# A change to a kernel

A Trainium2 kernel in raw Bass. Each change is traced through the code before it is run; then its result is given, and at the end why.

## The inputs

From the reference program:

~~~python
kernel_name = 'mk_adaln_ffn_d1_seqx_r2_87f809'
~~~

The reference program's inputs, by name, type and shape:

~~~text
x: float32 [32, 128, 2048]
cond_128: float32 [32, 128]
fside_S_0: float32 [128]
L0_cond_weight: float32 [128, 32, 9]
L0_cond_c_weight: float32 [128, 128]
L0_ffn_W_base: float32 [2048, 2048]
L0_ffn_b_base: float32 [2048]
L0_ffn_lora_A: float32 [16, 8, 2048]
L0_ffn_lora_B: float32 [16, 2048, 8]
L0_ffn_router_W: float32 [16, 2048]
L0_ffn_router_b: float32 [16]
L0_ffn_domain_prior: float32 [16]
L0_ffn_active: int32 [4]
~~~

## The kernel

This version passes the check below. Parts that the changes do not touch are left out, as marked.

~~~python
from contextlib import ExitStack
import concourse.bass as bass
from concourse import mybir
ALU = mybir.AluOpType
ACT = mybir.ActivationFunctionType
AX = mybir.AxisListType
F32 = mybir.dt.float32
F16 = mybir.dt.float16
BF16 = mybir.dt.bfloat16
I32 = mybir.dt.int32
ABSMAX = bass.bass_isa.ReduceOp.absmax
P = 128
N = 32
L = 2048
O = 2048
G = 4
CG = 32
K = 9
R = 4
M = L // R
TAP = K + R - 1
OC = 512
NOC = O // OC
KB = L // P
MB = M // P
E = 16
EA = 4
RK = 8
ZR = EA * RK
ZC = ZR + EA
SCALING = 16.0 / 8.0
EPS = 1e-12
EXPONENT = 0x7F800000
TOP = 2.0 ** 13
UNTOP = 2.0 ** -14
FLOOR = 2.0 ** -40
LAG = 4
# ... lines 38 to 44 stand in the diff
            return ctx.enter_context(nc.sbuf_tensor(name, shape, dt))
        def sem(name):
            return ctx.enter_context(nc.semaphore(name))
        W16 = sb("W16", [P, (NOC * KB + LAG) * 2 * OC], F16)
# ... lines 49 to 51 left out
        hs = sb("hs", [P, 2, OC], F32)
        h16 = sb("h16", [P, 2, 2, KB, P], F16)
        T16 = sb("T16", [P, 2, G, TAP * CG], F16)
        A16 = sb("A16", [P, KB, 2 * ZC], F16)
        Bs = sb("Bs", [P, 2, O], BF16)
# ... lines 57 to 59 left out
        identb = sb("identb", [P, P], BF16)
        zcat = sb("zcat", [P, 2, 2 * P], BF16)
        zT = sb("zT", [P, 2, 2 * P], BF16)
        sc = sb("sc", [P, 2, 8], F32)
# ... lines 64 to 71 stand in the diff
        zs = sb("zs", [P, 2 * ZC], F32)
        zr = sb("zr", [P, 2, ZR], F32)
        sm = sb("sm", [P, 24], F32)
        sel = sb("sel", [P, ZR], F32)
        selb = sb("selb", [P, ZR], BF16)
        selr = sb("selr", [P, EA], F32)
        acti = sb("acti", [P, EA], I32)
        part = sb("part", [P, 1], I32)
# ... lines 80 to 83 left out
        bias4 = sb("bias4", [P, EA], F32)
# ... lines 85 to 88 left out
        T32 = h16[:, 1, :, :, :].rearrange("p a k c -> p (a k c)").bitcast(F32)[:, 0:G * TAP * CG].rearrange("p (g c) -> p g c", g=G)
        early = h16[:, 0, :, :, :].rearrange("p a k c -> p (a k c)").bitcast(F32)
        cT_sb = early[:, 0:N]
        cwT_sb = early[:, P:2 * P]
        ctxn = early[0:N, 2 * P:3 * P]
# ... lines 94 to 99 stand in the diff
        AT32 = late[:, 2 * L:2 * L + KB * ZC].rearrange("p (k c) -> p k c", k=KB)
        BP = [late[:, 5 * L // 2 + i * O // 2:5 * L // 2 + (i + 1) * O // 2].bitcast(BF16) for i in range(3)]
        B_raw = xres[:, 1, :]
        B_rest = xres[:, 0, :]
        Y = [ctx.enter_context(nc.psum_tensor(f"Y{i}", [P, OC], F32)) for i in range(NOC)]
        C = [ctx.enter_context(nc.psum_tensor(f"C{i}", [P, OC], F32)) for i in range(2)]
        Z = ctx.enter_context(nc.psum_tensor("Z", [P, OC], F32))
        Z1 = ctx.enter_context(nc.psum_tensor("Z1", [P, OC], F32))
        Q = Z1[:, :].bitcast(BF16)
# ... lines 109 to 114 stand in the diff
        in_b = sem("in_b")
        in_W = [[sem(f"in_W{i}_{q}") for q in range(4)] for i in range(NOC)]
        iotas = sem("iotas")
        padded = sem("padded")
        bs_zeroed = sem("bs_zeroed")
        t_zeroed = sem("t_zeroed")
# ... lines 121 to 125 left out
        bias4_made = sem("bias4_made")
        ctx_made = sem("ctx_made")
        ctx_left = sem("ctx_left")
        ctx_stored = sem("ctx_stored")
        c_max = sem("c_max")
        c_allmax = sem("c_allmax")
        c_scale = sem("c_scale")
        t_hi = sem("t_hi")
        t_lo = sem("t_lo")
        a_picked = sem("a_picked")
        a_left = sem("a_left")
        a_max = sem("a_max")
        a_allmax = sem("a_allmax")
        a_scale = sem("a_scale")
        a_hi = sem("a_hi")
        a_lo = sem("a_lo")
        b_part = sem("b_part")
        b_rest = sem("b_rest")
        bias_part = sem("bias_part")
        bias_rows = sem("bias_rows")
# ... lines 146 to 156 stand in the diff
        x_max = sem("x_max")
        x_allmax = sem("x_allmax")
        max_seen = sem("max_seen")
        scale_step = sem("scale_step")
# ... lines 161 to 166 left out
        h_lo = sem("h_lo")
        z_done = sem("z_done")
        sm_step = sem("sm_step")
# ... lines 170 to 172 left out
        zT_ready = sem("zT_ready")
        y_done = sem("y_done")
        y_free = sem("y_free")
        out_done = sem("out_done")
# ... lines 177 to 188 stand in the diff
                row = ctx_rows[n:n + 1, :] if isinstance(n, int) else ctx_rows[bass.ds(n, 1), :]
                sp.dma_start(ctxb[:, :], row.partition_broadcast(P)).then_inc(c_in, 16)
            def load_x(n):
                sp.wait_ge(x_hi, n)
                sp.wait_ge(x_lo, n)
                sp.dma_start(xf[:, :, :], xc[n]).then_inc(x_in, 16)
                load_ctx(n)
            def load_res(n, b):
                sp.dma_start(xres[:, b, :], xr[n]).then_inc(xr_in[b], 16)
            def load_w(oc):
# ... lines 199 to 213 stand in the diff
            load_x(2)
# ... lines 215 to 221 stand in the diff
                sp.wait_ge(y_free, left + START_Y)
                sp.dma_start(out[t, :, oc * OC:(oc + 1) * OC], xres[:, b, oc * OC:(oc + 1) * OC]).then_inc(out_done, 16)
            for i, (t, oc) in enumerate(FIRST):
                if i == 6:
# ... lines 226 to 228 left out
            sp.wait_ge(out_done, 16 * len(FIRST))
            load_res(2, 0)
            load_res(3, 1)
            def tile(t, b, more_x, more_res):
# ... lines 233 to 238 left out
                if more_res:
                    sp.wait_ge(out_done, 64 * (t + 1))
                    load_res(t + 2, b)
            with sp.Fori(2, N - 4, 2) as t:
                for b in range(2):
                    tile(t + b, b, True, True)
            tile(N - 4, 0, True, True)
            for t in range(N - 3, N):
                tile(t, t % 2, False, t < N - 2)
# ... lines 248 to 253 stand in the diff
            nc.gpsimd.memset(xh[:, :, :, 0:1], 0.0).then_inc(padded, 1)
            nc.gpsimd.memset(xh[:, :, :, M + 1:M + 2], 0.0).then_inc(padded, 1)
            nc.gpsimd.memset(zcat[:, :, :], 0.0).then_inc(padded, 1)
# ... lines 257 to 283 stand in the diff
            act.wait_ge(ctx_made, 1)
            nc.scalar.copy(ctxn, Z[0:N, 0:P]).then_inc(ctx_left, 1)
            act.wait_ge(ctx_left, 1)
            act.dma_start(ctx_rows, ctxn).then_inc(ctx_stored, 16)
            act.wait_ge(prior_ready, 1)
            nc.scalar.activation(rbp[0:E, 2:3], rbp[0:E, 1:2], ACT.Ln).then_inc(log_ready, 1)
            def split_x(n, b):
                act.wait_ge(x_scale, n + 1)
                nc.scalar.activation(xh[:, 0, :, 1:M + 1], xf[:, :, :], ACT.Copy, scale=sc[:, b, 1:2]).then_inc(x_hi, 1)
            def split_h(n, b, mb):
                act.wait_ge(bank_free, 4 * n + mb + 1 + START_C)
                nc.scalar.activation(h16[:, b, 0, 4 * mb:4 * mb + 4, :].rearrange("p k c -> p (k c)"), hs[:, mb % 2, :],
                                     ACT.Copy, scale=sc[:, b, 2:3]).then_inc(h_hi, 1)
# ... lines 297 to 305 stand in the diff
            def copy_zT(t, b, turned):
# ... lines 307 to 350 stand in the diff
                split_h(2, 0, mb)
            split_x(3, 1)
            def tile(t, b, conv, split):
                exp(t)
                if conv:
                    split_h(t + 1, 1 - b, 0)
                    split_h(t + 1, 1 - b, 1)
# ... lines 358 to 366 left out
            tile(N - 2, 0, True, False)
            tile(N - 1, 1, False, False)
        @block.vector
        def _(dve):
            step = [0]
            def link(ins):
# ... lines 373 to 379 stand in the diff
            link(nc.vector.tensor_copy(actf[:, 0, :], acti[:, :]))
            link(nc.vector.tensor_scalar(actf[:, 1, :], actf[:, 0, :], 0.0, float(E), ALU.is_lt, ALU.mult))
            link(nc.vector.tensor_tensor(actf[:, 2, :], actf[:, 0, :], actf[:, 1, :], ALU.add))
            link(nc.vector.tensor_scalar(actf[:, 3, :], actf[:, 2, :], 0.0, float(E - 1), ALU.max, ALU.min))
            dve.wait_ge(iotas, 2)
            link(nc.vector.tensor_scalar(jrow[:, :], actf[:, 3, :], float(RK), None, ALU.mult))
            nc.vector.tensor_copy(iot, ioti)
            link(nc.vector.tensor_copy(pcol[:, :], part[:, :]))
            for j in range(EA):
                ins = nc.vector.tensor_scalar(sel[:, RK * j:RK * j + RK], iot[:, 0:RK], jrow[:, j:j + 1], None, ALU.add)
# ... lines 390 to 393 left out
            nc.vector.tensor_scalar(selr[:, :], actf[:, 3, :], pcol[:, 0:1], None, ALU.is_equal).then_inc(sel_ready, 1)
            dve.wait_ge(in_rb, 32)
            nc.vector.tensor_scalar(rbp[0:E, 1:2], rbp[0:E, 1:2], EPS, None, ALU.add).then_inc(prior_ready, 1)
            def max_x(n):
                dve.wait_ge(x_in, 16 * (n + 1))
                nc.vector.tensor_reduce(amx[:, 0:1], xf[:, :, :], AX.XY, ALU.max, apply_absolute_value=True).then_inc(x_max, 1)
            SCALE_STEPS = 7
            def scale_x(n, b):
                def wait(k):
                    dve.wait_ge(scale_step, SCALE_STEPS * n + k)
                if not (isinstance(n, int) and n == 0):
                    dve.wait_ge(h_lo, 4 * n)
                dve.wait_ge(x_allmax, n + 1)
                nc.vector.tensor_scalar(sc[:, b, 0:1], amx[:, 1:2], FLOOR, None, ALU.max).then_inc(scale_step, 1)
                wait(1)
# ... lines 409 to 421 stand in the diff
                wait(5)
                dve.wait_ge(c_in, 16 * (n + 1))
                nc.vector.tensor_tensor(sc[:, b, 2:3], tmp[:, 4:5], sc[:, b, 3:4], ALU.mult).then_inc(scale_step, 1)
                nc.vector.tensor_scalar(ctxs[:, :], ctxb[:, :], tmp[:, 5:6], None, ALU.mult).then_inc(scale_step, 1)
                wait(7)
                nc.vector.tensor_copy(tmp[:, 6:7], sc[:, b, 2:3]).then_inc(x_scale, 1)
            def split_x(n, b):
                dve.wait_ge(x_hi, n + 1)
                nc.vector.scalar_tensor_tensor(out=xh[:, 1, :, 1:M + 1], in0=xf[:, :, :], scalar=sc[:, b, 1:2],
                                               in1=xh[:, 0, :, 1:M + 1], op0=ALU.mult, op1=ALU.subtract).then_inc(x_lo, 1)
            def stage_h(n, mb):
                if mb >= 2 or not (isinstance(n, int) and n == 0):
                    dve.wait_ge(h_lo, 4 * n + mb - 1)
                dve.wait_ge(conv_done, 4 * n + mb + 1)
                nc.vector.tensor_tensor(hs[:, mb % 2, :].rearrange("p (r g c) -> p r g c", r=R, g=G),
                                        C[mb % 2][:, :].rearrange("p (g r c) -> p r g c", r=R, g=G),
                                        ctxs[:, :].rearrange("p (o g c) -> p o g c", o=1, g=G).to_broadcast([P, R, G, CG]),
                                        ALU.add).then_inc(bank_free, 1)
            def split_h(n, b, mb):
                dve.wait_ge(h_hi, 4 * n + mb + 1)
                nc.vector.scalar_tensor_tensor(out=h16[:, b, 1, 4 * mb:4 * mb + 4, :].rearrange("p k c -> p (k c)"), in0=hs[:, mb % 2, :],
                                               scalar=sc[:, b, 2:3], in1=h16[:, b, 0, 4 * mb:4 * mb + 4, :].rearrange("p k c -> p (k c)"),
                                               op0=ALU.mult, op1=ALU.subtract).then_inc(h_lo, 1)
            def conv_half(n, b, half):
                for mb in (2 * half, 2 * half + 1):
                    stage_h(n, mb)
# ... lines 448 to 468 stand in the diff
                nc.vector.tensor_scalar(wsc[:, oc, 0:1].bitcast(I32), wam[:, oc, 1:2].bitcast(I32), EXPONENT, EXPONENT,
                                        ALU.bitwise_and, ALU.bitwise_xor)
                link(nc.vector.tensor_scalar(wsc[:, oc, 1:2].bitcast(I32), wam[:, oc, 1:2].bitcast(I32), EXPONENT, None,
# ... lines 472 to 497 stand in the diff
            nc.vector.scalar_tensor_tensor(out=T16[:, 1, :, :], in0=T32, scalar=cst[:, 0:1],
# ... lines 499 to 539 stand in the diff
                nc.vector.tensor_tensor(zs[:, 0:ZC], zb[:, 0:ZC], zs[:, ZC:2 * ZC], ALU.add).then_inc(sm_step, 1)
                wait(2)
                nc.vector.scalar_tensor_tensor(out=sm[:, 0:4], in0=zs[:, ZR:ZC], scalar=yinv[:, b, 4:5], in1=bias4[:, :],
                                               op0=ALU.mult, op1=ALU.add).then_inc(sm_step, 1)
                wait(3)
                nc.vector.tensor_reduce(sm[:, 4:5], sm[:, 0:4], AX.X, ALU.max, negate=True).then_inc(sm_step, 1)
# ... lines 546 to 552 stand in the diff
                wait(7)
                def put(at, n, src):
                    return nc.vector.tensor_copy(zcat[:, b, at:at + n * ZR].rearrange("p (n c) -> p n c", n=n),
                                                 src.rearrange("p (o c) -> p o c", o=1).to_broadcast([P, n, ZR]))
                put(0, 3, zr[:, 0, :]).then_inc(sm_step, 1)
                wait(8)
                nc.vector.tensor_tensor(zr[:, 1, :], zr[:, 0, :], zcat[:, b, 0:ZR], ALU.subtract).then_inc(sm_step, 1)
                wait(9)
                put(3 * ZR, 2, zr[:, 1, :]).then_inc(sm_step, 1)
                wait(10)
                nc.vector.tensor_copy(zcat[:, b, 6 * ZR:6 * ZR + 3], sc[:, b, 3:4].to_broadcast([P, 3]))
                nc.vector.tensor_tensor(zcat[:, b, 5 * ZR:6 * ZR], zr[:, 1, :], zcat[:, b, 3 * ZR:4 * ZR], ALU.subtract).then_inc(z_ready, 1)
            def leave(t, b, oc, bank, done):
                dve.wait_ge(y_done, done)
                nc.vector.scalar_tensor_tensor(out=xres[:, b, oc * OC:(oc + 1) * OC], in0=bank[:, :], scalar=yinv[:, b, oc:oc + 1],
                                               in1=xres[:, b, oc * OC:(oc + 1) * OC], op0=ALU.mult, op1=ALU.add).then_inc(y_free, 1)
            def first(i):
                t, oc = FIRST[i]
# ... lines 571 to 586 stand in the diff
            first(5)
            max_x(2)
            link(nc.vector.tensor_copy(yinv[:, 0, 3:4], yinv[:, 0, 5:6]))
            link(nc.vector.tensor_copy(yinv[:, 1, 3:4], yinv[:, 1, 5:6]))
            scale_x(2, 0)
            split_x(2, 0)
            leave(0, 0, 3, FIRST_BANK[0, 3], 7)
# ... lines 594 to 622 left out
        def _(pe):
            def conv(n, mb, free):
                pe.wait_ge(bank_free, free)
                for g in range(G):
                    o = C[mb % 2][:, g * P:(g + 1) * P]
                    for a in range(3):
                        for xp, wp in ((0, 0), (0, 1), (1, 0)):
                            mm = nc.tensor.matmul(o, xh[:, xp, g, mb * P + 2 - a:mb * P + 2 - a + P],
                                                  T16[:, wp, g, a * P:(a + 1) * P],
                                                  start=(a == 0 and xp == 0 and wp == 0), stop=(a == 2 and xp == 1))
                mm.then_inc(conv_done, 1)
            def products(b, oc, bank, fresh=False, zbank=Z):
# ... lines 635 to 641 stand in the diff
                    nc.tensor.matmul(bank[:, :], hh, wslot(oc, kb, 1), start=False, stop=False)
                    if oc == 0:
                        nc.tensor.matmul(zb, hh, A16[:, kb, :], start=first, stop=False)
                    nc.tensor.matmul(bank[:, :], hl, wslot(oc, kb, 0), start=False, stop=False)
                    if oc == 0:
                        mm = nc.tensor.matmul(zb[:, 0:ZC], hl, A16[:, kb, 0:ZC], start=False, stop=last)
                if oc == 0:
                    mm.then_inc(z_done, 1)
            def turn(t, b, ready):
                pe.wait_ge(z_ready, ready)
                for i in range(2):
                    mm = nc.tensor.transpose(Q[:, (2 * b + i) * P:(2 * b + i + 1) * P], zcat[:, b, i * P:(i + 1) * P], identb[:, :])
                mm.then_inc(z_turned, 1)
            def lora(b, oc, bank):
                nc.tensor.matmul(bank[:, :], zT[:, b, 0:P], Bs[:, 0, oc * OC:(oc + 1) * OC], start=False, stop=False)
                nc.tensor.matmul(bank[:, :], zT[:, b, P:2 * P], Bs[:, 1, oc * OC:(oc + 1) * OC], start=False, stop=True).then_inc(y_done, 1)
            pe.wait_ge(in_ctx, 48)
            pe.wait_ge(padded, 1)
            nc.tensor.matmul(Z[0:N, 0:P], cT_sb, cwT_sb, start=True, stop=False)
# ... lines 661 to 670 stand in the diff
            nc.tensor.matmul(Z[:, 0:EA], rpbc, selr[0:E, :], start=True, stop=True).then_inc(bias4_made, 1)
            pe.wait_ge(padded, 3)
            pe.wait_ge(t_lo, 1)
# ... lines 674 to 698 stand in the diff
            turn(1, 1, 2)
            products(1, 1, FIRST_BANK[1, 1])
            pe.wait_ge(zT_ready, 2)
            pe.wait_ge(b_scaled, 2)
            for t, oc in FIRST[0:4]:
                lora(t, oc, FIRST_BANK[t, oc])
            products(0, 2, FIRST_BANK[0, 2], fresh=True)
# ... lines 706 to 720 left out
            def tile(t, b, more):
# ... lines 722 to 724 left out
                pe.wait_ge(h_lo, 4 * (t + 1))
# ... lines 726 to 748 left out
def kernel(**inputs):
# ... lines 750 to 753 left out
    arrays = {
        "xc": i["x"].reshape(N, G, CG, M, R).transpose(0, 4, 2, 1, 3).reshape(N, P, G, M),
        "xr": i["x"],
        "wconv": i["L0_cond_weight"].reshape(G, CG, CG, K)[:, :, :, ::-1].transpose(2, 0, 3, 1).reshape(CG, G, K * CG),
# ... lines 758 to 763 stand in the diff
        "loraB": i["L0_ffn_lora_B"].transpose(0, 2, 1).reshape(E * RK, O),
        "b_base": i["L0_ffn_b_base"].reshape(P, O // P),
        "router_b": i["L0_ffn_router_b"].reshape(E, 1),
        "prior": i["L0_ffn_domain_prior"].reshape(E, 1),
        "active": i["L0_ffn_active"].reshape(1, EA),
# ... lines 769 to 775 left out
~~~

## The check

Each version is built for the chip and then run in the instruction-level simulator with its race detector on. The run must end, and the outputs must be finite and agree with the reference within bounds. A version can fail by a data race, a semaphore race, a deadlock, NaN or inf, wrong values, a read of memory that it has not written, or a refusal by the build. The simulator fills memory that was never written with NaN and refuses most reads of bytes that still belong to an earlier tile.

## Change 1, to the kernel above

~~~diff
--- before.py
+++ after.py
@@ -38,7 +38,10 @@
 START_C = 2
 START_Y = NOC
 SM_STEPS = 10
-def adaln_ffn(nc, xc, xr, wconv, condT, cwT, bias, wt, loraA, routerW, loraB, b_base, router_b, prior, active, out):
+POOL_KB = [3, 6, 9, 12, 15]
+DVE_KB = [kb for kb in range(KB) if kb not in POOL_KB]
+POOL_HALF = 2
+def adaln_ffn(nc, xc, xr, wconv, condT, cwT, bias, cw, wt, loraA, routerW, loraB, b_base, router_b, prior, active, out):
     ctx_rows = nc.dram_tensor("ctx_rows", (N, P), F32).ap()
     with ExitStack() as ctx:
         def sb(name, shape, dt):
@@ -64,8 +67,9 @@
         tmp = sb("tmp", [P, 8], F32)
         yinv = sb("yinv", [P, 2, 8], F32)
         cst = sb("cst", [P, 16], F32)
-        cmx = sb("cmx", [P, 8], F32)
-        wmx = sb("wmx", [P, NOC, 4], F32)
+        cmx = sb("cmx", [P, 16], F32)
+        wmx = sb("wmx", [P, NOC, 2 + KB // 2], F32)
+        junk = sb("junk", [P, 2, OC], BF16)
         wam = sb("wam", [P, NOC, 2], F32)
         wsc = sb("wsc", [P, NOC, 2], F32)
         amx = sb("amx", [P, 2], F32)
@@ -94,6 +98,7 @@
         iot = early[:, 3 * P:4 * P]
         ioti = early[:, 4 * P:5 * P].bitcast(I32)
         rpbc = early[0:E, 5 * P:6 * P]
+        cw_sb = early[:, 6 * P:6 * P + CG * K]
         late = W32[:, ((NOC - 1) * KB + LAG) * OC:(NOC * KB + LAG) * OC]
         A_raw = late[:, 0:L]
         R_raw = late[0:E, L:2 * L]
@@ -109,6 +114,7 @@
         in_act = sem("in_act")
         in_ctx = sem("in_ctx")
         in_T = sem("in_T")
+        in_cw = sem("in_cw")
         in_A = sem("in_A")
         in_B = sem("in_B")
         in_rb = sem("in_rb")
@@ -146,11 +152,15 @@
         b_picked = sem("b_picked")
         b_left = sem("b_left")
         b_scaled = sem("b_scaled")
+        w_sum = sem("w_sum")
+        w_qmax = sem("w_qmax")
         w_max = sem("w_max")
         w_allmax = sem("w_allmax")
         w_scale = sem("w_scale")
         w_hi = sem("w_hi")
         w_lo = sem("w_lo")
+        w_scaled = sem("w_scaled")
+        w_plo = sem("w_plo")
         x_in = sem("x_in")
         c_in = sem("c_in")
         xr_in = [sem("xr_in0"), sem("xr_in1")]
@@ -177,12 +187,18 @@
         block = ctx.enter_context(nc.Block())
         FIRST = [(0, 0), (1, 0), (0, 1), (1, 1), (0, 2), (1, 2), (0, 3), (1, 3)]
         FIRST_BANK = {(0, 0): Y[0], (1, 0): C[0], (0, 1): Y[1], (1, 1): C[1], (0, 2): Y[2], (1, 2): C[0], (0, 3): Y[3], (1, 3): Y[3]}
+        B_BANK = [(Y[2], Y[3]), (Y[1], Z1)]
         def wslot(oc, kb, half):
             at = ((oc * KB + kb) * 2 + half) * OC
             return W16[:, at:at + OC]
         def wraw(oc, kb, n=1):
             at = (oc * KB + kb + LAG) * OC
             return W32[:, at:at + n * OC]
+        def low_wait(eng, oc, kb):
+            if kb in POOL_KB:
+                eng.wait_ge(w_plo, oc * len(POOL_KB) + POOL_KB.index(kb) + 1)
+            else:
+                eng.wait_ge(w_lo, oc * len(DVE_KB) + DVE_KB.index(kb) + 1)
         @block.sync
         def _(sp):
             def load_ctx(n):
@@ -199,15 +215,15 @@
                 for q in range(4):
                     sp.dma_start(wraw(oc, 4 * q, 4), wt[oc, :, q * 4 * OC:(q + 1) * 4 * OC]).then_inc(in_W[oc][q], 16)
             sp.dma_start(xf[:, :, :], xc[0]).then_inc(x_in, 16)
+            sp.dma_start(A_raw, loraA).then_inc(in_A, 16)
             sp.wait_ge(t_zeroed, 1)
             for r in range(R):
                 sp.dma_start(T32[r * CG:(r + 1) * CG, :, r * CG:(r + K) * CG], wconv).then_inc(in_T, 16)
-            sp.dma_start(A_raw, loraA).then_inc(in_A, 16)
-            sp.dma_start(R_raw, routerW).then_inc(in_A, 16)
             sp.wait_ge(ctx_stored, 16)
             load_ctx(0)
+            sp.dma_start(R_raw, routerW).then_inc(in_A, 16)
+            sp.dma_start(B_raw, loraB).then_inc(in_B, 16)
             load_w(0)
-            sp.dma_start(B_raw, loraB).then_inc(in_B, 16)
             load_x(1)
             load_w(1)
             load_w(2)
@@ -215,7 +231,6 @@
             sp.wait_ge(a_lo, 2)
             sp.wait_ge(b_picked, NOC)
             load_w(3)
-            sp.wait_ge(b_rest, 2)
             load_res(0, 0)
             load_res(1, 1)
             def store(t, b, oc, left):
@@ -248,6 +263,7 @@
             sp.wait_ge(out_done, 64 * N)
         @block.gpsimd
         def _(pool):
+            nc.gpsimd.memset(T32, 0.0).then_inc(t_zeroed, 1)
             nc.gpsimd.iota(ioti, [[1, P]], base=0, channel_multiplier=0).then_inc(iotas, 1)
             nc.gpsimd.iota(part[:, :], [[0, 1]], base=0, channel_multiplier=1).then_inc(iotas, 1)
             nc.gpsimd.memset(onesr[:, :], 1.0).then_inc(padded, 1)
@@ -257,27 +273,50 @@
             pool.wait_ge(padded, 4)
             nc.gpsimd.memset(Bs[ZR * 2:P, 1, :], 0.0).then_inc(bs_zeroed, 1)
             pool.wait_ge(bs_zeroed, 1)
+            def low(oc, kbs):
+                for kb in kbs:
+                    pool.wait_ge(w_scaled, oc * len(POOL_KB) + POOL_KB.index(kb) + 1)
+                    nc.gpsimd.tensor_tensor(wslot(oc, kb, 1), wraw(oc, kb), wslot(oc, kb, 0), ALU.subtract).then_inc(w_plo, 1)
+            def all_max(oc):
+                pool.wait_ge(w_max, oc + 1)
+                nc.gpsimd.partition_all_reduce(wam[:, oc, 1:2], wam[:, oc, 0:1], P, ABSMAX).then_inc(w_allmax, 1)
             pool.wait_ge(x_max, 1)
             nc.gpsimd.partition_all_reduce(amx[:, 1:2], amx[:, 0:1], P, ABSMAX).then_inc(x_allmax, 1)
             pool.wait_ge(c_max, 1)
-            nc.gpsimd.partition_all_reduce(cmx[:, 4:6], cmx[:, 0:2], P, ABSMAX).then_inc(c_allmax, 1)
+            nc.gpsimd.partition_all_reduce(cmx[:, 8:11], cmx[:, 0:3], P, ABSMAX).then_inc(c_allmax, 1)
+            pool.wait_ge(c_allmax, 1)
+            pool.wait_ge(b_part, 1)
+            nc.gpsimd.tensor_tensor(B_rest, B_raw, BP[0], ALU.subtract).then_inc(b_rest, 1)
+            pool.wait_ge(b_rest, 1)
             pool.wait_ge(a_max, 1)
-            nc.gpsimd.partition_all_reduce(cmx[:, 6:8], cmx[:, 2:4], P, ABSMAX).then_inc(a_allmax, 1)
+            nc.gpsimd.partition_all_reduce(cmx[:, 11:13], cmx[:, 3:5], P, ABSMAX).then_inc(a_allmax, 1)
+            all_max(0)
+            pool.wait_ge(w_allmax, 1)
+            low(0, POOL_KB[0:POOL_HALF])
+            pool.wait_ge(w_plo, POOL_HALF)
             pool.wait_ge(x_max, 2)
             nc.gpsimd.partition_all_reduce(amx[:, 1:2], amx[:, 0:1], P, ABSMAX).then_inc(x_allmax, 1)
-            for oc in range(NOC):
-                pool.wait_ge(w_max, oc + 1)
-                nc.gpsimd.partition_all_reduce(wam[:, oc, 1:2], wam[:, oc, 0:1], P, ABSMAX).then_inc(w_allmax, 1)
+            pool.wait_ge(x_allmax, 2)
+            low(0, POOL_KB[POOL_HALF:])
+            pool.wait_ge(b_part, 2)
+            nc.gpsimd.tensor_tensor(BP[2], B_rest, BP[1], ALU.subtract).then_inc(b_rest, 1)
+            pool.wait_ge(b_rest, 2)
+            for oc in range(1, NOC):
+                all_max(oc)
+                pool.wait_ge(w_allmax, oc + 1)
+                low(oc, POOL_KB)
+                pool.wait_ge(w_plo, (oc + 1) * len(POOL_KB))
             with pool.Fori(2, N, 1) as n:
                 pool.wait_ge(x_max, n + 1)
                 pool.sem_inc(max_seen, 1)
                 nc.gpsimd.partition_all_reduce(amx[:, 1:2], amx[:, 0:1], P, ABSMAX).then_inc(x_allmax, 1)
         @block.scalar
         def _(act):
+            act.dma_start(acti[:, :], active.partition_broadcast(P)).then_inc(in_act, 16)
             act.dma_start(cT_sb, condT).then_inc(in_ctx, 16)
             act.dma_start(cwT_sb, cwT).then_inc(in_ctx, 16)
             act.dma_start(biasr[:, :], bias).then_inc(in_ctx, 16)
-            act.dma_start(acti[:, :], active.partition_broadcast(P)).then_inc(in_act, 16)
+            act.dma_start(cw_sb, cw).then_inc(in_cw, 16)
             act.dma_start(rbp[0:E, 0:1], router_b).then_inc(in_rb, 16)
             act.dma_start(rbp[0:E, 1:2], prior).then_inc(in_rb, 16)
             act.dma_start(braw[:, 0, :], b_base).then_inc(in_b, 16)
@@ -297,9 +336,26 @@
             def split_w(oc, kbs):
                 act.wait_ge(w_scale, oc + 1)
                 for kb in kbs:
-                    if oc * KB + kb >= LAG:
-                        act.wait_ge(w_lo, oc * KB + kb - LAG + 1)
-                    nc.scalar.activation(wslot(oc, kb, 0), wraw(oc, kb), ACT.Copy, scale=wsc[:, oc, 0:1]).then_inc(w_hi, 1)
+                    if kb in POOL_KB:
+                        nc.scalar.activation(wraw(oc, kb), wraw(oc, kb), ACT.Copy, scale=wsc[:, oc, 0:1]).then_inc(w_scaled, 1)
+                        act.wait_ge(w_scaled, oc * len(POOL_KB) + POOL_KB.index(kb) + 1)
+                    if kb >= LAG:
+                        low_wait(act, oc, kb - LAG)
+                    elif oc:
+                        low_wait(act, oc - 1, KB + kb - LAG)
+                    if kb in POOL_KB:
+                        nc.scalar.copy(wslot(oc, kb, 0), wraw(oc, kb)).then_inc(w_hi, 1)
+                    else:
+                        nc.scalar.activation(wslot(oc, kb, 0), wraw(oc, kb), ACT.Copy, scale=wsc[:, oc, 0:1]).then_inc(w_hi, 1)
+            def sum_w(oc, qs):
+                for q in qs:
+                    act.wait_ge(in_W[oc][q], 16)
+                    for kb in range(4 * q, 4 * q + 4):
+                        n = oc * KB // 2 + kb - KB // 2
+                        if n >= 2:
+                            act.wait_ge(w_sum, n - 1)
+                        nc.scalar.activation(junk[:, n % 2, :], wraw(oc, kb), ACT.Abs,
+                                             accum_out=wmx[:, oc, 2 + kb - KB // 2:3 + kb - KB // 2]).then_inc(w_sum, 1)
             def exp(t):
                 act.wait_ge(sm_step, SM_STEPS * t + 4)
                 nc.scalar.activation(sm[:, 8:12], sm[:, 0:4], ACT.Exp, bias=sm[:, 4:5], accum_out=sm[:, 12:13]).then_inc(sm_exp, 1)
@@ -307,44 +363,53 @@
                 act.wait_ge(z_turned, turned)
                 nc.scalar.copy(zT[:, b, :], Q[:, b * 2 * P:(b + 1) * 2 * P]).then_inc(zT_ready, 1)
             act.wait_ge(c_scale, 1)
+            act.wait_ge(in_T, 16 * R)
             nc.scalar.activation(T16[:, 0, :, :], T32, ACT.Copy, scale=cst[:, 0:1]).then_inc(t_hi, 1)
             split_x(0, 0)
-            act.wait_ge(a_picked, 1)
+            act.wait_ge(a_picked, 2)
             for i in range(2):
                 nc.scalar.copy(AT32[:, i * KB // 2:(i + 1) * KB // 2, :],
                                Y[i][:, 0:KB // 2 * ZC].rearrange("p (k c) -> p k c", c=ZC)).then_inc(a_left, 1)
+            act.wait_ge(in_B, 16)
+            nc.scalar.copy(BP[0], B_raw).then_inc(b_part, 1)
+            sum_w(0, [2])
             act.wait_ge(ctx_stored, 16)
             act.wait_ge(bias4_made, 1)
-            for mb in range(MB):
-                split_h(0, 0, mb)
+            split_h(0, 0, 0)
+            split_h(0, 0, 1)
+            sum_w(0, [3])
+            split_h(0, 0, 2)
+            split_h(0, 0, 3)
             act.wait_ge(a_scale, 1)
-            nc.scalar.activation(A16[:, :, 0:ZR], AT32[:, :, 0:ZR], ACT.Copy, scale=cst[:, 2:3]).then_inc(a_hi, 1)
-            nc.scalar.activation(A16[:, :, ZR:ZC], AT32[:, :, ZR:ZC], ACT.Copy, scale=cst[:, 3:4]).then_inc(a_hi, 1)
-            act.wait_ge(in_B, 16)
-            nc.scalar.copy(BP[0], B_raw).then_inc(b_part, 1)
+            nc.scalar.activation(A16[:, :, 0:ZR], AT32[:, :, 0:ZR], ACT.Copy, scale=cst[:, 3:4]).then_inc(a_hi, 1)
+            nc.scalar.activation(A16[:, :, ZR:ZC], AT32[:, :, ZR:ZC], ACT.Copy, scale=cst[:, 4:5]).then_inc(a_hi, 1)
+            split_w(0, range(KB // 2))
             split_x(1, 1)
+            split_w(0, range(KB // 2, KB))
             act.wait_ge(b_rest, 1)
             nc.scalar.copy(BP[1], B_rest).then_inc(b_part, 1)
+            sum_w(1, [2, 3])
             act.wait_ge(t_lo, 1)
             for mb in range(MB):
                 split_h(1, 1, mb)
             for oc in range(NOC):
                 act.wait_ge(b_picked, oc + 1)
                 o = slice(oc * OC, (oc + 1) * OC)
-                nc.scalar.mul(Bs[:, 0, o], Y[2 - 2 * (oc % 2)][:, :], SCALING).then_inc(b_left, 1)
-                nc.scalar.mul(Bs[0:2 * ZR, 1, o], Y[3 - 2 * (oc % 2)][0:2 * ZR, :], SCALING).then_inc(b_left, 1)
+                nc.scalar.mul(Bs[:, 0, o], B_BANK[oc % 2][0][:, :], SCALING).then_inc(b_left, 1)
+                nc.scalar.mul(Bs[0:2 * ZR, 1, o], B_BANK[oc % 2][1][0:2 * ZR, :], SCALING).then_inc(b_left, 1)
             act.wait_ge(bias_part, 1)
             act.wait_ge(bs_zeroed, 1)
             for i in range(3):
                 act.dma_start(Bs[2 * ZR + i:2 * ZR + i + 1, 1, :], bpart[:, i, :]).then_inc(bias_rows, 16)
-            split_w(0, range(KB))
             split_w(1, range(KB))
+            sum_w(2, [2, 3])
             exp(0)
             exp(1)
             split_w(2, range(KB // 2))
             copy_zT(0, 0, 2)
             copy_zT(1, 1, 2)
             split_w(2, range(KB // 2, KB))
+            sum_w(3, [2, 3])
             split_w(3, range(KB))
             split_x(2, 0)
             for mb in range(MB):
@@ -373,7 +438,6 @@
                 step[0] += 1
                 ins.then_inc(dve_link, 1)
                 dve.wait_ge(dve_link, step[0])
-            nc.vector.memset(T32, 0.0).then_inc(t_zeroed, 1)
             nc.vector.memset(cmx[:, :], FLOOR).then_inc(y_free, START_Y)
             nc.vector.memset(tmp[:, :], 0.0).then_inc(bank_free, START_C)
             dve.wait_ge(in_act, 16)
@@ -409,13 +473,13 @@
                 nc.vector.tensor_scalar(tmp[:, 0:1].bitcast(I32), sc[:, b, 0:1].bitcast(I32), EXPONENT, EXPONENT,
                                         ALU.bitwise_and, ALU.bitwise_xor)
                 nc.vector.tensor_scalar(tmp[:, 1:2].bitcast(I32), sc[:, b, 0:1].bitcast(I32), EXPONENT, None, ALU.bitwise_and)
-                nc.vector.tensor_scalar(tmp[:, 2:3], sc[:, b, 0:1], cst[:, 8:9], cst[:, 9:10], ALU.mult, ALU.add).then_inc(scale_step, 1)
+                nc.vector.tensor_scalar(tmp[:, 2:3], sc[:, b, 0:1], cmx[:, 10:11], cmx[:, 9:10], ALU.mult, ALU.add).then_inc(scale_step, 1)
                 wait(2)
                 nc.vector.tensor_scalar(tmp[:, 3:4].bitcast(I32), tmp[:, 2:3].bitcast(I32), EXPONENT, EXPONENT,
                                         ALU.bitwise_and, ALU.bitwise_xor)
                 nc.vector.tensor_scalar(sc[:, b, 4:5].bitcast(I32), tmp[:, 2:3].bitcast(I32), EXPONENT, None, ALU.bitwise_and)
                 nc.vector.tensor_scalar(sc[:, b, 1:2], tmp[:, 0:1], TOP, None, ALU.mult)
-                nc.vector.tensor_scalar(tmp[:, 4:5], tmp[:, 1:2], UNTOP, cst[:, 4:5], ALU.mult, ALU.mult).then_inc(scale_step, 1)
+                nc.vector.tensor_scalar(tmp[:, 4:5], tmp[:, 1:2], UNTOP, cst[:, 8:9], ALU.mult, ALU.mult).then_inc(scale_step, 1)
                 wait(3)
                 nc.vector.tensor_scalar(sc[:, b, 3:4], tmp[:, 3:4], TOP, None, ALU.mult).then_inc(scale_step, 1)
                 nc.vector.tensor_scalar(tmp[:, 5:6], sc[:, b, 1:2], cst[:, 0:1], None, ALU.mult).then_inc(scale_step, 1)
@@ -448,21 +512,20 @@
                 for mb in (2 * half, 2 * half + 1):
                     split_h(n, b, mb)
             def make_scales(lo, hi):
-                link(nc.vector.tensor_scalar(cmx[:, 4 + lo:4 + hi], cmx[:, 4 + lo:4 + hi], FLOOR, None, ALU.max))
-                nc.vector.tensor_scalar(cst[:, lo:hi].bitcast(I32), cmx[:, 4 + lo:4 + hi].bitcast(I32), EXPONENT, EXPONENT,
+                link(nc.vector.tensor_scalar(cmx[:, 8 + lo:8 + hi], cmx[:, 8 + lo:8 + hi], FLOOR, None, ALU.max))
+                nc.vector.tensor_scalar(cst[:, lo:hi].bitcast(I32), cmx[:, 8 + lo:8 + hi].bitcast(I32), EXPONENT, EXPONENT,
                                         ALU.bitwise_and, ALU.bitwise_xor)
-                link(nc.vector.tensor_scalar(cst[:, 4 + lo:4 + hi].bitcast(I32), cmx[:, 4 + lo:4 + hi].bitcast(I32), EXPONENT, None,
+                link(nc.vector.tensor_scalar(cst[:, 8 + lo:8 + hi].bitcast(I32), cmx[:, 8 + lo:8 + hi].bitcast(I32), EXPONENT, None,
                                              ALU.bitwise_and))
-                nc.vector.tensor_scalar(cst[:, 4 + lo:4 + hi], cst[:, 4 + lo:4 + hi], UNTOP, None, ALU.mult)
-                if lo == 0:
-                    nc.vector.tensor_scalar(cst[:, 8:9], cmx[:, 4:5], float(K * CG), None, ALU.mult)
-                    nc.vector.tensor_copy(cst[:, 9:10], cmx[:, 5:6])
+                nc.vector.tensor_scalar(cst[:, 8 + lo:8 + hi], cst[:, 8 + lo:8 + hi], UNTOP, None, ALU.mult)
                 return nc.vector.tensor_scalar(cst[:, lo:hi], cst[:, lo:hi], TOP, None, ALU.mult)
-            def prepare_w(oc):
-                for q in range(4):
+            def max_w(oc, qs):
+                for q in qs:
                     dve.wait_ge(in_W[oc][q], 16)
-                    ins = nc.vector.tensor_reduce(wmx[:, oc, q:q + 1], wraw(oc, 4 * q, 4), AX.X, ALU.max, apply_absolute_value=True)
-                link(ins)
+                    nc.vector.tensor_reduce(wmx[:, oc, q:q + 1], wraw(oc, 4 * q, 4), AX.X, ALU.max, apply_absolute_value=True).then_inc(w_qmax, 1)
+            def scale_w(oc):
+                dve.wait_ge(w_sum, (oc + 1) * KB // 2)
+                dve.wait_ge(w_qmax, 2 * (oc + 1))
                 nc.vector.tensor_reduce(wam[:, oc, 0:1], wmx[:, oc, :], AX.X, ALU.max).then_inc(w_max, 1)
                 dve.wait_ge(w_allmax, oc + 1)
                 link(nc.vector.tensor_scalar(wam[:, oc, 1:2], wam[:, oc, 1:2], FLOOR, None, ALU.max))
@@ -472,26 +535,30 @@
                                              ALU.bitwise_and))
                 nc.vector.tensor_scalar(wsc[:, oc, 1:2], wsc[:, oc, 1:2], UNTOP, UNTOP, ALU.mult, ALU.mult)
                 nc.vector.tensor_scalar(wsc[:, oc, 0:1], wsc[:, oc, 0:1], TOP, None, ALU.mult).then_inc(w_scale, 1)
+            def low_w(oc, kbs):
                 dve.wait_ge(w_scale, oc + 1)
-                for kb in range(KB):
-                    dve.wait_ge(w_hi, oc * KB + kb + 1)
-                    nc.vector.scalar_tensor_tensor(out=wslot(oc, kb, 1), in0=wraw(oc, kb), scalar=wsc[:, oc, 0:1],
-                                                   in1=wslot(oc, kb, 0), op0=ALU.mult, op1=ALU.subtract).then_inc(w_lo, 1)
+                for kb in kbs:
+                    if kb in DVE_KB:
+                        dve.wait_ge(w_hi, oc * KB + kb + 1)
+                        nc.vector.scalar_tensor_tensor(out=wslot(oc, kb, 1), in0=wraw(oc, kb), scalar=wsc[:, oc, 0:1],
+                                                       in1=wslot(oc, kb, 0), op0=ALU.mult, op1=ALU.subtract).then_inc(w_lo, 1)
+            def scale_b(oc):
                 dve.wait_ge(b_left, 2 * NOC)
                 dve.wait_ge(bias_rows, 48)
                 nc.vector.tensor_scalar(Bs[:, :, oc * OC:(oc + 1) * OC], Bs[:, :, oc * OC:(oc + 1) * OC], wsc[:, oc, 0:1], None,
                                         ALU.mult).then_inc(b_scaled, 1)
+            dve.wait_ge(in_cw, 16)
+            nc.vector.tensor_reduce(cmx[:, 0:1], cw_sb, AX.X, ALU.max, apply_absolute_value=True)
+            nc.vector.tensor_reduce(cmx[:, 2:3], cw_sb, AX.X, ALU.add, apply_absolute_value=True)
+            dve.wait_ge(ctx_left, 1)
+            nc.vector.tensor_reduce(cmx[0:N, 1:2], ctxn, AX.X, ALU.max, apply_absolute_value=True).then_inc(c_max, 1)
             max_x(0)
-            dve.wait_ge(ctx_left, 1)
-            nc.vector.tensor_reduce(cmx[0:N, 1:2], ctxn, AX.X, ALU.max, apply_absolute_value=True)
-            dve.wait_ge(in_T, 16 * R)
-            nc.vector.tensor_reduce(cmx[:, 0:1], T32, AX.XY, ALU.max, apply_absolute_value=True).then_inc(c_max, 1)
+            dve.wait_ge(c_allmax, 1)
+            make_scales(0, 3).then_inc(c_scale, 1)
             dve.wait_ge(log_ready, 1)
             link(nc.vector.tensor_tensor(rbp[0:E, 3:4], rbp[0:E, 2:3], rbp[0:E, 0:1], ALU.add))
             link(nc.vector.memset(rpbc, 0.0))
             nc.vector.tensor_scalar(rpbc, rpbc, rbp[0:E, 3:4], None, ALU.add).then_inc(rpb_ready, 1)
-            dve.wait_ge(c_allmax, 1)
-            make_scales(0, 2).then_inc(c_scale, 1)
             dve.wait_ge(c_scale, 1)
             scale_x(0, 0)
             dve.wait_ge(t_hi, 1)
@@ -499,41 +566,45 @@
                                            in1=T16[:, 0, :, :], op0=ALU.mult, op1=ALU.subtract).then_inc(t_lo, 1)
             split_x(0, 0)
             dve.wait_ge(a_left, 2)
-            nc.vector.tensor_reduce(cmx[:, 2:3], AT32[:, :, 0:ZR], AX.XY, ALU.max, apply_absolute_value=True)
-            nc.vector.tensor_reduce(cmx[:, 3:4], AT32[:, :, ZR:ZC], AX.XY, ALU.max, apply_absolute_value=True).then_inc(a_max, 1)
+            nc.vector.tensor_reduce(cmx[:, 3:4], AT32[:, :, 0:ZR], AX.XY, ALU.max, apply_absolute_value=True)
+            nc.vector.tensor_reduce(cmx[:, 4:5], AT32[:, :, ZR:ZC], AX.XY, ALU.max, apply_absolute_value=True).then_inc(a_max, 1)
+            conv_half(0, 0, 0)
+            max_w(0, [0, 1])
+            conv_half(0, 0, 1)
+            dve.wait_ge(a_allmax, 1)
+            make_scales(3, 5).then_inc(a_scale, 1)
+            scale_w(0)
+            dve.wait_ge(bias4_made, 1)
+            nc.vector.tensor_copy(bias4[:, :], Z[:, 0:EA])
+            dve.wait_ge(a_hi, 2)
+            nc.vector.scalar_tensor_tensor(out=A16[:, :, ZC:ZC + ZR], in0=AT32[:, :, 0:ZR], scalar=cst[:, 3:4],
+                                           in1=A16[:, :, 0:ZR], op0=ALU.mult, op1=ALU.subtract).then_inc(a_lo, 1)
+            nc.vector.scalar_tensor_tensor(out=A16[:, :, ZC + ZR:2 * ZC], in0=AT32[:, :, ZR:ZC], scalar=cst[:, 4:5],
+                                           in1=A16[:, :, ZR:ZC], op0=ALU.mult, op1=ALU.subtract).then_inc(a_lo, 1)
+            low_w(0, range(KB // 2))
+            max_x(1)
+            scale_x(1, 1)
+            split_x(1, 1)
+            low_w(0, range(KB // 2, KB))
             dve.wait_ge(in_b, 16)
             link(nc.vector.tensor_copy(bpart[:, 0, :], braw[:, 0, :]))
             link(nc.vector.tensor_tensor(braw[:, 1, :], braw[:, 0, :], bpart[:, 0, :], ALU.subtract))
             link(nc.vector.tensor_copy(bpart[:, 1, :], braw[:, 1, :]))
             nc.vector.tensor_tensor(bpart[:, 2, :], braw[:, 1, :], bpart[:, 1, :], ALU.subtract).then_inc(bias_part, 1)
-            dve.wait_ge(a_allmax, 1)
-            make_scales(2, 4).then_inc(a_scale, 1)
-            dve.wait_ge(a_scale, 1)
-            dve.wait_ge(bias4_made, 1)
-            nc.vector.tensor_copy(bias4[:, :], Z[:, 0:EA])
-            conv_half(0, 0, 0)
-            conv_half(0, 0, 1)
-            dve.wait_ge(a_hi, 2)
-            nc.vector.scalar_tensor_tensor(out=A16[:, :, ZC:ZC + ZR], in0=AT32[:, :, 0:ZR], scalar=cst[:, 2:3],
-                                           in1=A16[:, :, 0:ZR], op0=ALU.mult, op1=ALU.subtract).then_inc(a_lo, 1)
-            nc.vector.scalar_tensor_tensor(out=A16[:, :, ZC + ZR:2 * ZC], in0=AT32[:, :, ZR:ZC], scalar=cst[:, 3:4],
-                                           in1=A16[:, :, ZR:ZC], op0=ALU.mult, op1=ALU.subtract).then_inc(a_lo, 1)
-            max_x(1)
-            scale_x(1, 1)
-            split_x(1, 1)
-            dve.wait_ge(b_part, 1)
-            nc.vector.tensor_tensor(B_rest, B_raw, BP[0], ALU.subtract).then_inc(b_rest, 1)
-            dve.wait_ge(b_part, 2)
-            nc.vector.tensor_tensor(BP[2], B_rest, BP[1], ALU.subtract).then_inc(b_rest, 1)
+            max_w(1, [0, 1])
             conv_half(1, 1, 0)
             conv_half(1, 1, 1)
+            scale_w(1)
+            low_w(1, range(KB))
+            scale_b(0)
+            scale_b(1)
             def softmax(t, b, bank=Z):
                 def wait(k):
                     dve.wait_ge(sm_step, SM_STEPS * t + k)
                 if not (isinstance(t, int) and t == 0):
                     dve.wait_ge(z_ready, t)
                 dve.wait_ge(z_done, t + 1)
-                nc.vector.tensor_scalar(yinv[:, b, 4:5], sc[:, b, 4:5], cst[:, 7:8], UNTOP, ALU.mult, ALU.mult)
+                nc.vector.tensor_scalar(yinv[:, b, 4:5], sc[:, b, 4:5], cst[:, 12:13], UNTOP, ALU.mult, ALU.mult)
                 zb = bank[:, 0:2 * ZC]
                 nc.vector.tensor_copy(zs[:, ZC:2 * ZC], zb[:, ZC:2 * ZC]).then_inc(sm_step, 1)
                 wait(1)
@@ -546,7 +617,7 @@
                 dve.wait_ge(sm_exp, t + 1)
                 nc.vector.reciprocal(sm[:, 13:14], sm[:, 12:13]).then_inc(sm_step, 1)
                 wait(5)
-                nc.vector.tensor_scalar(sm[:, 16:20], sm[:, 8:12], sm[:, 13:14], cst[:, 6:7], ALU.mult, ALU.mult).then_inc(sm_step, 1)
+                nc.vector.tensor_scalar(sm[:, 16:20], sm[:, 8:12], sm[:, 13:14], cst[:, 11:12], ALU.mult, ALU.mult).then_inc(sm_step, 1)
                 wait(6)
                 nc.vector.tensor_tensor(zr[:, 0, :].rearrange("p (j r) -> p j r", j=EA), zs[:, 0:ZR].rearrange("p (j r) -> p j r", j=EA),
                                         sm[:, 16:20].rearrange("p (j o) -> p j o", o=1).to_broadcast([P, EA, RK]), ALU.mult).then_inc(sm_step, 1)
@@ -571,16 +642,20 @@
                 link(nc.vector.tensor_scalar(yinv[:, t, oc:oc + 1], wsc[:, oc, 1:2], sc[:, t, 4:5], None, ALU.mult))
                 leave(t, t, oc, FIRST_BANK[t, oc], i + 1)
             dve.wait_ge(padded, 4)
-            prepare_w(0)
-            prepare_w(1)
+            max_w(2, [0, 1])
             softmax(0, 0)
             softmax(1, 1, Z1)
-            prepare_w(2)
+            scale_w(2)
+            low_w(2, range(KB))
+            scale_b(2)
+            max_w(3, [0, 1])
             dve.wait_ge(xr_in[0], 16)
             dve.wait_ge(xr_in[1], 16)
             for i in range(4):
                 first(i)
-            prepare_w(3)
+            scale_w(3)
+            low_w(3, range(KB))
+            scale_b(3)
             for t in range(2):
                 nc.vector.tensor_scalar(yinv[:, t, 5:6], sc[:, t, 4:5], wsc[:, 3, 1:2], None, ALU.mult)
             first(4)
@@ -635,7 +710,7 @@
                 zb = zbank[:, 0:2 * ZC]
                 for kb in range(KB):
                     if fresh:
-                        pe.wait_ge(w_lo, oc * KB + kb + 1)
+                        low_wait(pe, oc, kb)
                     hh, hl = h16[:, b, 0, kb, :], h16[:, b, 1, kb, :]
                     first, last = kb == 0, kb == KB - 1
                     nc.tensor.matmul(bank[:, :], hh, wslot(oc, kb, 0), start=first, stop=False)
@@ -661,10 +736,13 @@
             nc.tensor.matmul(Z[0:N, 0:P], onesr[:, 0:N], biasr[:, :], start=False, stop=True).then_inc(ctx_made, 1)
             pe.wait_ge(sel_ready, 1)
             pe.wait_ge(in_A, 32)
+            def picked(kb):
+                return Y[kb // 8][:, (kb % 8) * ZC:(kb % 8 + 1) * ZC]
             for kb in range(KB):
-                c = Y[kb // 8][:, (kb % 8) * ZC:(kb % 8 + 1) * ZC]
-                nc.tensor.matmul(c[:, 0:ZR], A_raw[:, kb * P:(kb + 1) * P], sel[:, :], start=True, stop=True)
-                mm = nc.tensor.matmul(c[:, ZR:ZC], R_raw[:, kb * P:(kb + 1) * P], selr[0:E, :], start=True, stop=True)
+                mm = nc.tensor.matmul(picked(kb)[:, 0:ZR], A_raw[:, kb * P:(kb + 1) * P], sel[:, :], start=True, stop=True)
+            mm.then_inc(a_picked, 1)
+            for kb in range(KB):
+                mm = nc.tensor.matmul(picked(kb)[:, ZR:ZC], R_raw[:, kb * P:(kb + 1) * P], selr[0:E, :], start=True, stop=True)
             mm.then_inc(a_picked, 1)
             pe.wait_ge(rpb_ready, 1)
             pe.wait_ge(ctx_left, 1)
@@ -674,25 +752,24 @@
             pe.wait_ge(x_lo, 1)
             for mb in range(MB):
                 conv(0, mb, mb + 1)
+            pe.wait_ge(a_lo, 2)
+            pe.wait_ge(h_lo, 4)
+            products(0, 0, FIRST_BANK[0, 0], fresh=True)
             pe.wait_ge(x_lo, 2)
             for mb in range(MB):
                 conv(1, mb, MB + mb + 1)
             pe.wait_ge(b_rest, 2)
-            pe.wait_ge(a_left, 2)
             for oc in range(NOC):
                 if oc >= 2:
                     pe.wait_ge(b_left, 2 * (oc - 1))
-                for bank, parts in ((Y[2 - 2 * (oc % 2)], (0, 1, 2, 0)), (Y[3 - 2 * (oc % 2)], (1, 0))):
+                for bank, parts in zip(B_BANK[oc % 2], ((0, 1, 2, 0), (1, 0))):
                     for i, p in enumerate(parts):
                         mm = nc.tensor.matmul(bank[i * ZR:(i + 1) * ZR, :], selb[:, :], BP[p][:, oc * OC:(oc + 1) * OC],
                                               start=True, stop=True)
                 mm.then_inc(b_picked, 1)
-            pe.wait_ge(a_lo, 2)
-            pe.wait_ge(b_left, 2 * NOC)
-            pe.wait_ge(h_lo, 4)
-            products(0, 0, FIRST_BANK[0, 0], fresh=True)
             pe.wait_ge(h_lo, 8)
             pe.wait_ge(bank_free, 2 * MB + START_C)
+            pe.wait_ge(b_left, 2 * NOC)
             products(1, 0, FIRST_BANK[1, 0], zbank=Z1)
             products(0, 1, FIRST_BANK[0, 1], fresh=True)
             turn(0, 0, 2)
@@ -758,6 +835,7 @@
         "condT": i["cond_128"].T,
         "cwT": i["L0_cond_c_weight"].T,
         "bias": i["fside_S_0"].reshape(1, P),
+        "cw": i["L0_cond_weight"].reshape(P, CG * K),
         "wt": i["L0_ffn_W_base"].reshape(NOC, OC, MB, P, R).transpose(0, 3, 2, 4, 1).reshape(NOC, P, KB * OC),
         "loraA": i["L0_ffn_lora_A"].reshape(E * RK, MB, P, R).transpose(0, 1, 3, 2).reshape(E * RK, L),
         "routerW": i["L0_ffn_router_W"].reshape(E, MB, P, R).transpose(0, 1, 3, 2).reshape(E, L),
~~~

### Trace

1. Hunks in order.
 - Constants: `POOL_KB=[3,6,9,12,15]`, `DVE_KB` (11 entries), `POOL_HALF=2`; new argument `cw`.
 - `cmx` grows to 16 columns, `wmx` to 10, new `junk`; `cw_sb` aliases `early` columns 768 to 1056.
 - Semaphores `in_cw`, `w_sum`, `w_qmax`, `w_scaled`, `w_plo`.
 - `B_BANK` moves two picks to Y[1] and Z1; `low_wait` picks `w_plo` or `w_lo`.
 - SP: load order changes; the wait on `b_rest` before `load_res` goes.
 - Pool: T32 memset, `low`, `all_max`, B residuals.
 - ACT: `split_w` scales Pool blocks in place in `wraw`, then copies; `sum_w` added; order changed.
 - DVE: `prepare_w` becomes `max_w`, `scale_w`, `low_w`, `scale_b`; constants move in `cst` and `cmx`.
 - PE: `low_wait`, picks split into two loops, `products(0,0)` moved before `conv(1)`.
 - Host: the `cw` array.

2. Space and aliases. `early` holds 2*16*128*2/4 = 2048 float32 per partition, so 1056 fits, and `rpbc` ends at 768 where `cw_sb` begins. Could `split_h(0,0,*)` overwrite `cw_sb` before DVE has read it? ACT waits on `bank_free` of `stage_h(0,mb)`. That follows the conv, which needs `t_lo`, `c_scale` and `c_allmax`; the all-reduce waited on `c_max`, incremented after both `cw_sb` reductions on DVE. Closed by that chain. T32 spans 1536 of 2048 words in the other half; SP waits on `t_zeroed` before its DMAs, and ACT now waits `in_T, 16 * R`. Closed.

3. Columns of `cmx`. Inputs 0..2 reduce into 8..10, and 3..4 into 11..12. `make_scales(0,3)` touches `cmx[:,8:11]`, `cst[:,0:3]` and `cst[:,8:11]`; `make_scales(3,5)` touches 11..12. Readers: `cst[:,8:9]` for the conv weight, 11 for A, 12 for the router, `cmx[:,10:11]` for the absolute row sum and `cmx[:,9:10]` for ctx. All agree with their writers.

4. `wmx`. `max_w(oc,[0,1])` fills columns 0 and 1 from kb 0..7. `sum_w` for kb 8..15 fills 2..9. Ten columns are written and ten read. `scale_w(oc)` waits on `w_sum` 8(oc+1) and `w_qmax` 2(oc+1), matching 8 and 2 increments per oc. A sum of absolute values bounds the maximum from above, so the scale shrinks by some binades only; hi and lo float16 parts retain ample precision. `junk` slot reuse: n=2 waits `w_sum` 1, so n=0 is finished. This one holds.

5. Order for the start-up, tested for a cycle. DVE issues `c_max` then `max_x(0)` before waiting `c_allmax`; Pool waits `x_max` 1 then `c_max` 1. No cycle. Pool then needs `b_part` 1: ACT after `in_B`, which SP loads after `ctx_stored`. Then `a_max`, which needs `a_left` 2, which needs `a_picked` 2. Then `w_max` 1: `scale_w(0)` comes after `conv_half(0,0,1)`, and ACT reaches `sum_w(0,[3])` after two `split_h`, which `conv_half(0,0,0)` feeds. DVE's `max_x(1)` follows `low_w(0, range(8))`, and Pool's second x all-reduce follows blocks 3 and 6, which ACT scales inside `split_w(0, range(8))`. PE's `products(0,0)` waits on the second half; DVE reaches it after `split_x(1,1)`, which needs `h_lo` 4 and `c_in` 32. The remainder of `load_ctx` is left out. No cycle is visible in what is printed.

6. PSUM. `products(0,0)` writes Y[0] and Z after `a_lo` 2. DVE copied `Z[:,0:EA]` to `bias4` before the instructions that increment `a_lo`, and `a_left` 2 precedes it, so Y[0] and Y[1] have been read. B picks use Y2, Y3, Y1, Z1; the third reuses the first pair after `b_left` 2. `products(1,0,zbank=Z1)` waits `b_left` 8. The banks are separated by these waits. The removed `b_rest` wait in SP is covered, since `b_picked` 4 follows PE's `b_rest` 2.

7. Now the Pool low part, oc=0, kb=3. Pool runs
 `pool.wait_ge(w_scaled, oc * len(POOL_KB) + POOL_KB.index(kb) + 1)`, that is `w_scaled >= 1`, then
 `tensor_tensor(wslot(oc, kb, 1), wraw(oc, kb), wslot(oc, kb, 0), ALU.subtract)`.
 It reads two operands. `wraw(0,3)` is written by the in-place activation that increments `w_scaled`: ordered. `wslot(0,3,0)` is written by whom? By the ACT line `nc.scalar.copy(wslot(oc, kb, 0), wraw(oc, kb)).then_inc(w_hi, 1)`, which comes after ACT's own `w_scaled` wait and increments only `w_hi`. Does Pool wait on `w_hi` anywhere? Every Pool wait in this stretch is printed: `w_scaled`, `w_max`, `w_allmax`, `w_plo`, `x_max`, `b_part`, and the like. None is `w_hi`.

8. Could something else order the pair? For kb=3 with oc=0, neither `if kb >= LAG` nor `elif oc` applies. ACT issues the copy as soon as `w_scaled` is 1, the same event that releases Pool. The Trainium skill's overview states that the engines run in parallel and synchronize only through semaphores, so the copy's write and Pool's read start together on the same 1024 bytes per partition. The preceding Pool waits (`w_allmax` 1, `w_plo`) concern earlier work and say nothing about this copy. This is a read and a write with no order, on every schedule. Had Pool started first, it would read bytes below the raw region (word 1536, while raw starts at word 2048), which no printed line has written earlier; so a read of unwritten memory is a possible consequence.

9. Middle trip, kb=6 at oc=0. ACT waits for the low part of kb 2 through `low_wait(act, 0, 2)` before copying into slot 6, since slot 6 overlaps `wraw(0,2)`. Pool needs only `w_scaled` 2, so its write to `wslot(0,6,1)` also lacks that wait and can strike the second half of `wraw(0,2)`, which DVE may still be reading. That is a second unordered pair of the same origin. Last trip, oc=3, kb=15: `w_scaled` 20, again without `w_hi`.

10. DVE by contrast: `low_w` waits `w_hi, oc * KB + kb + 1` before reading its high part, and ACT raises `w_hi` once per kb on both branches, so those counts are right. PE relies on `w_plo` for block 3, which certifies Pool's finish but not ACT's copy.

11. Weighing. Buffers, banks, counts and start-up order close on the printed lines. The Pool subtraction reads the high half with only `w_scaled` waited for, unordered against the ACT copy from its first trip. An unwritten read may follow from it, but the race is present on every schedule, and the detector is likely to name it. Forecast: a data race on `wslot(0,3,0)` between ACT and Pool.

Verdict before the run: it fails with a data race (chance of passing: 4 in 100).

### Result

The version failed with a data race.

~~~text
RaceCondition: Single-core race (core 0)
READ(W16) without proper synchronization with prior op WRITE(W16) which is Activation instruction #35, but this READ is only synchronized with Activation instructions through #34.
Prior Instruction I-435 : ACT TensorCopy wait:S[w_scaled]>=1 out=[dt.float16@W16_set+3072:[[69632, 128], [1, 512]]] in=[dt.float32@W16_set+3584:[[34816, 128], [1, 512]]]  update:S[w_hi]++1
Current Instruction I-304 :  PL TensorTensor wait:S[w_scaled]>=1 out=[dt.float16@W16_set+3584:[[69632, 128], [1, 512]]] in=[dt.float32@W16_set+3584:[[34816, 128], [1, 512]], dt.float16@W16_set+3072:[[69632, 128], [1, 512]]] op=AluOpType.subtract  update:S[w_plo]++1
~~~

## Trying a fix

Steps 7 and 8 found it: Pool I-304 reads `wslot(0,3,0)` at offset 3072, the output of ACT copy I-435 (#35), while synchronized only through #34. Waiting for that block's `w_hi` count in `low` also closes step 9's trips.

~~~diff
--- before.py
+++ after.py
@@ -276,5 +276,5 @@
             def low(oc, kbs):
                 for kb in kbs:
-                    pool.wait_ge(w_scaled, oc * len(POOL_KB) + POOL_KB.index(kb) + 1)
+                    pool.wait_ge(w_hi, oc * KB + kb + 1)
                     nc.gpsimd.tensor_tensor(wslot(oc, kb, 1), wraw(oc, kb), wslot(oc, kb, 0), ALU.subtract).then_inc(w_plo, 1)
             def all_max(oc):
~~~

ACT raises `w_hi` once per block, so count `oc * KB + kb + 1` covers the copy, the in-place scaling before it and ACT's earlier `low_wait` on the overlapped raw block. Block 3 then waits for count 4, block 6 for 7; ACT reaches both without needing Pool's result for that block, so no cycle appears. What remains is a fault hidden behind the first, in the reordered start-up or left-out lines; a pass is likelier. Chance of passing: 80 in 100.

The patched version passed the check.

The run confirms the one-line patch in the simulator; it was not run on a chip. It cures the fault: Pool now starts after the last write of both operands. Waiting for the copy gives up only the overlap that was the race, and no part of the change. Step 9's second pair is closed by the same line, though no run tested it alone. No other printed place shows this slip.

## Why change 1 failed

The rule that decides the case: a count certifies only the instructions that raised it and what is ordered before them. It comes from the message and the code's semaphores. Before the change, DVE made every low part after waiting for that block's `w_hi`. The Trainium skill's overview calls unsynchronized access to the same memory a real hazard, so a chip could subtract a stale high half (not run).

The trace in hindsight. The forecast of a data race was right, by the real cause, and step 7 decided it.

Step 8 has one false detail: "The preceding Pool waits (`w_allmax` 1, `w_plo`)". Before block 3 of `oc=0` no `w_plo` wait stands; `pool.wait_ge(w_plo, POOL_HALF)` comes after that `low` call. The conclusion is unaffected.

Step 9's second pair recounts correctly: `wslot(0,6,1)` covers words 3328 to 3584, inside `wraw(0,2)`, words 3072 to 3584. The patched version lacks it, because `w_hi` 7 follows ACT's `low_wait` on block 2.

Step 5 has a false detail too: it says that the remainder of `load_ctx` is left out, but both lines of its body are printed. The pass of the patched version supports the start-up check, in the simulator only.

To carry over. When work on a block moves to another engine or one stage becomes two instructions, check for each operand of the consumer that a wait covers its last writer, by that writer's own semaphore or by one whose increment is ordered after that write. The patch does the second for `wraw`: its last writer raises `w_scaled`, and `w_hi` follows it. Check also that the waits cover the last accesses to the bytes that the consumer overwrites, as in step 9's second pair.
